# A change to a kernel

A Trainium2 kernel in raw Bass. Each change is traced through the code before it is run; then its result is given, and at the end why.

## The kernel

This version passes the check below. Parts that the changes do not touch are left out, as marked.

~~~python
from contextlib import ExitStack
import concourse.bass as bass
from concourse import mybir
F32 = mybir.dt.float32
BF16 = mybir.dt.bfloat16
I32 = mybir.dt.int32
I16 = mybir.dt.int16
ALU = mybir.AluOpType
ACT = mybir.ActivationFunctionType
AX = mybir.AxisListType
P = 128
HEADS = 8
GROUP = 8
SUB = GROUP // 2
STREAMS = 8
REC = 12
LO = 64
EPS = 1e-5
PAIRS = GROUP // 2
PEEL = 5
RING = 3
FRONT = PEEL * GROUP
PAD_BIAS = -3.0e38
FLOOR = -1.0e38
TINY = 1.0e-30
RESET_AT = 240
SEED = float(0x5F3759DF - (1 << 31))
WHOLE = 12582912.0
NO_COL = 1 << 20
def layer_kernel(nc, x, src, dst, edge_bias, Wq, bq, Wk, bk, Wv, bv, Wo, bo, ln1_g, ln1_b,
                 ln2_g, ln2_b, W1, b1, W2, b2, out):
    L, C = x.shape
    E = src.shape[0]
    HID = W1.shape[1]
    D = C // HEADS
    NT = L // P
    KT = C // P
    HT = HID // P
    HI = L // LO
    COLS = E // P
    STEPS = COLS // STREAMS
    SPI = STEPS // NT
    TB = COLS // P
    RPP = L // P
    NAREA = (E // GROUP + 6 * L) // PEEL
    NBLK = NAREA * PEEL
    SH = SUB * HEADS
    FOLD = P // SH
    PADN = 80
    SCALE = float(D) ** -0.5
# ... lines 51 to 54 left out
    srcT = nc.dram_tensor("srcT", [COLS, P], I16, kind="Internal").ap()
    hiT = nc.dram_tensor("hiT", [COLS, P], I16, kind="Internal").ap()
    records = nc.dram_tensor("records", [NBLK * GROUP, REC], F32, kind="Internal").ap()
    row_info = nc.dram_tensor("row_info", [L, 4], F32, kind="Internal").ap()
    row_key = nc.dram_tensor("row_key", [L], F32, kind="Internal").ap()
    n_groups = nc.dram_tensor("n_groups", [1, NT + 1], I32, kind="Internal").ap()
    q_rows = nc.dram_tensor("q_rows", [L, C], F32, kind="Internal").ap()
    x_rows = nc.dram_tensor("x_rows", [L, 2 * C], F32, kind="Internal").ap()
    kv = nc.dram_tensor("kv", [L, 2 * C], F32, kind="Internal").ap()
    blocks = records.rearrange("(n g) r -> n (g r)", g=GROUP)
    areas = records.rearrange("(n g) r -> n (g r)", g=FRONT)
    with ExitStack() as ctx:
        def sb(name, shape, dt=F32):
            return ctx.enter_context(nc.sbuf_tensor(name, shape, dt))
        def sem(name):
            return ctx.enter_context(nc.semaphore(name))
        HALF = GROUP * 2 * C
        region_a = sb("region_a", [P, RING * HALF])
        KV = [region_a[:, r * HALF:(r + 1) * HALF].rearrange("p (s c) -> p s c", s=GROUP) for r in range(RING)]
        pos_a = [0]
        def early(words):
            v = region_a[:, pos_a[0]:pos_a[0] + words]
            pos_a[0] += words
            return v
        edge_sb = early(COLS * HEADS)
        src_f, hi_f, lo_f = (early(COLS) for _ in range(3))
        int_a, int_b, dst_i = (early(COLS).bitcast(I32) for _ in range(3))
        x_in = early(C)
        srcb = [early(STREAMS * P // 2).bitcast(I16) for _ in range(2)]
# ... lines 84 to 88 left out
        used_early = pos_a[0]
        assert used_early <= RING * HALF
        region_b = sb("region_b", [P, KT * C + KT * HID + HT * C])
        Wqkv = region_b[:, 0:3 * KT * C].rearrange("p (w k n) -> p w k n", w=3, k=KT)
# ... lines 93 to 96 left out
        REGION_C = 17536
        region_c = sb("region_c", [P, REGION_C])
        pos_c = [0]
        def part(words):
            v = region_c[:, pos_c[0]:pos_c[0] + words]
            pos_c[0] += words
            return v
# ... lines 104 to 116 left out
        tri, triT = part(P), part(P)
        iota_i = part(P).bitcast(I32)
        deg, width, cum, blk, ones_lo, rid_f, key_w = (part(LO)[0:HI, :] for _ in range(7))
        deg_i, nb_i, rid_i = (part(LO)[0:HI, :].bitcast(I32) for _ in range(3))
        info_w = part(4 * LO)[0:HI, :].rearrange("h (l w) -> h l w", w=4)
        iota_f = part(P)
# ... lines 123 to 131 left out
        row_q = part(2 * C)
        rec_all = part(4 * FRONT * REC).rearrange("p (s r) -> p s r", r=REC)
        x_w = part(2 * C)
        turned_in, turned_out = part(C), part(C)
# ... lines 136 to 142 left out
        assert max(used_sort, pos_c[0]) <= REGION_C
        pos_i = [sb(f"pos_i{i}", [P, STREAMS], I32) for i in range(2)]
        part_i = sb("part_i", [P, 1], I32)
        part_f = sb("part_f", [P, 1])
        ident = sb("ident", [P, P])
        fold = sb("fold", [P, SH])
        quarter_f = sb("quarter_f", [P, 1])
        quarter_i = sb("quarter_i", [P, 1], I32)
        ones = sb("ones", [1, P])
        eps_t = sb("eps_t", [P, 1])
        offs = sb("offs", [HI, 1])
        ng_f = sb("ng_f", [NT, 1])
        ng_i = sb("ng_i", [NT, 1], I32)
        ln1_cols = sb("ln1_cols", [P, 2, KT])
        ln2_cols = sb("ln2_cols", [P, 2, KT])
# ... lines 158 to 168 left out
        row_l = sb("row_l", [P, 4])
        row_x = sb("row_x", [P, 1], I32)
        page = sb("page", [P, 1])
        past = sb("past", [P, 1])
        area_i = sb("area_i", [P, 1], I32)
        cols = [sb(f"cols{r}", [P, GROUP], I32) for r in range(RING)]
        out_idx = sb("out_idx", [P, 1], I32)
        sc = sb("sc", [P, GROUP + 1, HEADS])
        pr = sb("pr", [P, GROUP + 2, HEADS])
        m_run = sb("m_run", [P, HEADS])
        l_run = sb("l_run", [P, HEADS])
        l_inv = sb("l_inv", [P, HEADS])
        bank = [ctx.enter_context(nc.psum_tensor(f"bank{i}", [P, 512], F32)) for i in range(8)]
        count_ps = bank[0][0:HI, :]
        sel_ps = [bank[1], bank[6]]
        turn_ps = bank[2]
        rows_ps = bank[7][:, 0:NT * 4]
        qkv_ps = bank[3:6]
        scT_ps, sc_ps = bank[0][:, 0:2 * P], bank[0][:, 2 * P:2 * P + 2 * SH]
        vT_ps, acc_ps = bank[1], bank[7]
        wo_ps, y_ps = bank[3], bank[4]
        h_ps = bank[5:7]
        names = """kv00 kv01 kv02 kv03 kv10 kv11 kv12 kv13 kv20 kv21 kv22 kv23 more_loaded rec_loaded src_loaded edges_loaded weights_loaded consts_a pad_ready
            table_cleared keys_ready turned turned_sb turned_out onehots_free onehots_ready hist_done prefix_in
            prefix_out info_ready info_out keys_loaded srcb0 srcb1 srcb_used hit_ready g_done sel_free oh1_ready
            counted1 table_ready pos_ready rec_ready scat0 scat1 x_loaded stats1 std1 z1_ready z1_turned z1_sb x_out
            qkv_done qkv_sb qkv_out place_ready placed rows_ready ng_turned ng_ready ng_out phase1_dve phase1_act
            phase1_pe weights2 q_loaded xb_ready xb_loaded cols_ready row_ready prods_a prods_b scT_ready
            scT_sb_ready sc_summed sc_ready p_ready v_pair0 v_pair1 v_pair2 v_pair3 summed0 summed1 summed2 summed3 landed0 landed1 landed2 landed3 vT_sb_ready acc_ready acc_taken
            att_ready att_turned
            att_sb wo_done z2_ready z2_turned z2_sb h_done0 h_done1 h_act0 h_act1 h_ready0 h_ready1 y_done y_taken out_ready out_sent consts_c
            s_ready quiet restarted pool_held dve_held sp_held""".split()
        S = {n: sem(n) for n in names}
        SRCB = [S["srcb0"], S["srcb1"]]
        SCAT = [S["scat0"], S["scat1"]]
        DMA_COUNTS = [S[f"kv{r}{pair}"] for r in range(RING) for pair in range(PAIRS)] + [S["more_loaded"]]
        H_ACT, H_READY = [S["h_act0"], S["h_act1"]], [S["h_ready0"], S["h_ready1"]]
        H_DONE = [S["h_done0"], S["h_done1"]]
        LANDED = [S[f"landed{pair}"] for pair in range(PAIRS)]
        V_READY = [S[f"v_pair{pair}"] for pair in range(PAIRS)]
        SUMMED = [S[f"summed{pair}"] for pair in range(PAIRS)]
        PRODS = [S["prods_a"], S["prods_b"]]
        KVS = [[S[f"kv{h}{pair}"] for pair in range(PAIRS)] for h in range(RING)]
        block = ctx.enter_context(nc.Block())
        def load_count(eng, t):
            return eng.value_load(n_groups[0:1, bass.ds(t, 1)], min_val=3, max_val=NBLK)
        def tiles(eng):
            if eng.engine == mybir.EngineType.PE:
                return nc.Fori(0, NT, engines=[eng.engine], hint_back_edge=True)
            return nc.Fori(0, NT, engines=[eng.engine], head_slot={eng.engine: 0})
        def further(eng, n, body):
            with eng.If(n > 3):
                with nc.Fori(3, n, engines=[eng.engine], head_slot={eng.engine: 0} if eng.engine == mybir.EngineType.PE else None) as i:
                    body(i)
            eng.nop()
        @block.sync
        def _(sp):
# ... lines 226 to 236 left out
            for to, b in ((bo_all, bo), (b2_all, b2)):
                sp.dma_start(to, b.rearrange("(a n) -> a n", a=1).broadcast_to([P, C])).then_inc(S["weights_loaded"], 16)
            with nc.allow_non_contiguous_dma(reason="vectors of a few KB to columns"):
                for to, (g, b) in ((ln1_cols, (ln1_g, ln1_b)), (ln2_cols, (ln2_g, ln2_b))):
                    sp.dma_start(to[:, 0, :], g.rearrange("(k p) -> p k", p=P)).then_inc(S["weights_loaded"], 16)
                    sp.dma_start(to[:, 1, :], b.rearrange("(k p) -> p k", p=P)).then_inc(S["weights_loaded"], 16)
                sp.dma_start(b1_col[:, :], b1.rearrange("(k p) -> p k", p=P)).then_inc(S["weights_loaded"], 16)
            sp.wait_ge(S["turned_sb"], 2)
            for to, of in ((srcT, qx_row), (hiT, kv_row)):
                sp.dma_start(to.rearrange("(b c) e -> c b e", c=P),
                             of.bitcast(I16)[:, 0:COLS].rearrange("p (b e) -> p b e", b=TB)).then_inc(S["turned_out"], 16)
            sp.wait_ge(S["info_ready"], 1)
            sp.dma_start(row_info.rearrange("(h l) w -> h (l w)", h=HI),
# ... lines 250 to 258 left out
            def load_chunks(st, b):
                sp.wait_ge(S["srcb_used"], st + 1)
                sp.dma_start(srcb[b], chunk[bass.ds(st, 1), :].broadcast_to([P, STREAMS * P])).then_inc(SRCB[b], 16)
                sp.dma_start(hib[b], chunk_hi[bass.ds(st, 1), :].broadcast_to([HI, STREAMS * P])).then_inc(SRCB[b], 16)
            sp.dma_start(x_in, x[0:P, :]).then_inc(S["x_loaded"], 16)
            for b in range(2):
                load_chunks(b, b)
            with tiles(sp) as it:
                sp.wait_ge(S["xb_ready"], it + 1)
                sp.dma_start(x_rows[bass.ts(it, P), :], xb_row).then_inc(S["x_out"], 16)
                for j in range(2, SPI):
                    load_chunks(it * SPI + j, j % 2)
                with sp.If(it < NT - 1):
                    nxt = nc.s_assert_within(it + 1, 1, NT - 1, skip_runtime_bounds_check_because="the If has it < NT - 1")
                    nxt = sp.snap(nxt)
                    sp.wait_ge(S["z1_ready"], it + 1)
                    sp.dma_start(x_in, x[bass.ts(nxt, P), :]).then_inc(S["x_loaded"], 16)
                    for b in range(2):
                        load_chunks(nxt * SPI + b, b)
                sp.wait_ge(S["qkv_sb"], it * 3 + 3)
                sp.sem_inc(S["sp_held"], 1)
                sp.dma_start(q_rows[bass.ts(it, P), :], qx_row[:, 0:C]).then_inc(S["qkv_out"], 16)
                sp.dma_start(kv[bass.ts(it, P), :], kv_row).then_inc(S["qkv_out"], 16)
            with nc.allow_non_contiguous_dma(reason="one word a tile"):
                sp.wait_ge(S["ng_ready"], 1)
                sp.dma_start(n_groups[0:1, 0:NT].rearrange("a t -> t a"), ng_i[:, :]).then_inc(S["ng_out"], 16)
            sp.wait_ge(S["phase1_pe"], 1)
            sp.wait_ge(S["phase1_dve"], 1)
            sp.dma_start(Wo_sb, Wo.rearrange("(k p) n -> p k n", p=P)).then_inc(S["weights2"], 16)
            sp.dma_start(W1_sb, W1.rearrange("(k p) n -> p k n", p=P)).then_inc(S["weights2"], 16)
            sp.dma_start(W2_sb, W2.rearrange("(k p) n -> p k n", p=P)).then_inc(S["weights2"], 16)
            sp.wait_ge(S["ng_out"], 16)
            ring, since, need, n_resets = (sp.alloc_register(f"sp_{name}") for name in ("ring", "since", "need", "resets"))
            for r in (ring, since, need, n_resets):
                sp.reg_mov(r, 0)
            def arrived(r):
                if r == 0:
                    with sp.If(sp.snap(since) >= RESET_AT):
                        sp.reg_add(n_resets, n_resets, 1)
                        sp.sem_inc(S["quiet"], 1)
                        sp.wait_ge(S["restarted"], sp.snap(n_resets))
                        sp.sem_inc(S["sp_held"], 1)
                        sp.reg_mov(since, 0)
                        sp.reg_mov(need, 0)
                    sp.reg_add(since, since, 1)
                    sp.reg_add(need, need, 32)
                for pair in range(PAIRS):
                    sp.wait_ge(KVS[r][pair], sp.snap(need))
                    sp.sem_inc(LANDED[pair], 1)
                sp.reg_mov(ring, (r + 1) % RING)
            with tiles(sp) as t:
                n = load_count(sp, t)
                with sp.Fori(0, n) as i:
                    with sp.If(sp.snap(ring) < 1):
                        arrived(0)
                    with sp.Else():
                        with sp.If(sp.snap(ring) < 2):
                            arrived(1)
                        with sp.Else():
                            arrived(2)
        @block.gpsimd
        def _(pool):
            def hold(semaphore, value):
                pool.wait_ge(semaphore, value)
                pool.sem_inc(S["pool_held"], 1)
            pool.iota(iota_i[:, :], pattern=[[1, P]], base=0, channel_multiplier=0).then_inc(S["consts_a"], 1)
            pool.iota(part_i[:, :], pattern=[[0, 1]], base=0, channel_multiplier=1).then_inc(S["consts_a"], 1)
            pool.iota(rid_i[:, :], pattern=[[1, LO]], base=0, channel_multiplier=LO).then_inc(S["consts_a"], 1)
            pool.memset(pad_rec[:, :, 0:HEADS], PAD_BIAS).then_inc(S["pad_ready"], 1)
            pool.memset(pad_rec[:, :, HEADS:HEADS + 1].bitcast(I32), NO_COL).then_inc(S["pad_ready"], 1)
            pool.memset(pad_rec[:, :, HEADS + 1:REC], 0.0).then_inc(S["pad_ready"], 1)
            pool.memset(rec_w[0][:, :, HEADS + 1:REC], 0.0).then_inc(S["consts_c"], 1)
            pool.memset(rec_w[1][:, :, HEADS + 1:REC], 0.0).then_inc(S["consts_c"], 1)
            pool.memset(region_a[:, used_early:], 0.0).then_inc(S["consts_c"], 1)
            pool.wait_ge(S["consts_c"], 3)
            pool.memset(hib_rest, 0.0).then_inc(S["consts_c"], 1)
            pool.wait_ge(S["consts_c"], 4)
            pool.wait_ge(S["table_cleared"], 16 * (NBLK * GROUP // (P * PADN)))
            with tiles(pool) as it:
                for j in range(SPI):
                    hold(S["pos_ready"], it * SPI + j + 1)
                    hold(S["rec_ready"], it * SPI + j + 1)
                    for s in range(STREAMS):
                        pool.indirect_dma_start(records, bass.IndirectOffsetOnAxis(ap=pos_i[j % 2][:, s:s + 1], axis=0),
                                                rec_w[j % 2][:, s, :], None).then_inc(SCAT[j % 2], 16)
            for h in range(2):
                pool.wait_ge(SCAT[h], 16 * STREAMS * STEPS // 2)
            pool.wait_ge(S["qkv_out"], 32 * NT)
            pool.wait_ge(S["x_out"], 16 * NT)
            pool.wait_ge(S["phase1_dve"], 1)
            pool.wait_ge(S["phase1_act"], 1)
            pool.wait_ge(S["ng_out"], 16)
            pool.wait_ge(S["phase1_pe"], 1)
            pool.wait_ge(S["rows_ready"], 1)
            names = "groups now ring side off page_left late pages since n_resets n_late n_row n_sent n_x count".split()
            groups, now, ring, side, off, page_left, late, pages, since, n_resets, n_late, n_row, n_sent, n_x, count = (
                pool.alloc_register(f"pool_{name}") for name in names)
            for r in (groups, ring, side, off, late, pages, since, n_resets, n_late, n_row, n_sent, n_x):
                pool.reg_mov(r, 0)
            pool.reg_mov(now, 1)
            def take_rows(to, of):
                pool.tensor_copy(to, of).then_inc(S["row_ready"], 1)
                pool.reg_add(n_row, n_row, 1)
                hold(S["row_ready"], pool.snap(n_row))
            def load_tile(u):
                pool.indirect_dma_start(rec_all[:, u * FRONT:(u + 1) * FRONT, :].rearrange("p s r -> p (s r)"), None, areas,
                                        bass.IndirectOffsetOnAxis(ap=row_w[:, 1:2].bitcast(I32), axis=0)).then_inc(S["rec_loaded"], 16)
                pool.indirect_dma_start(row_q[:, u * C:(u + 1) * C], None, q_rows,
                                        bass.IndirectOffsetOnAxis(ap=row_w[:, 0:1].bitcast(I32), axis=0)).then_inc(S["q_loaded"], 16)
            def load_x(u):
                take_rows(row_x[:, :], tile_row(u)[:, 0:1])
                pool.indirect_dma_start(x_w, None, x_rows, bass.IndirectOffsetOnAxis(ap=row_x[:, 0:1], axis=0)).then_inc(S["xb_loaded"], 16)
            def send(u):
                pool.indirect_dma_start(out, bass.IndirectOffsetOnAxis(ap=out_idx[:, 0:1], axis=0), s_all[:, u * C:(u + 1) * C], None).then_inc(S["out_sent"], 16)
            def tile_row(u):
                return row_all[:, u, :].rearrange("p a w -> p (a w)").bitcast(I32)
            def late_page(t):
                take_rows(row_l[:, :].bitcast(I32), tile_row(bass.ds(t, 1)))
                with pool.If(pool.snap(pages) > 0):
                    pool.tensor_scalar(page[:, :], page[:, :], 1.0, None, ALU.add).then_inc(S["row_ready"], 1)
                with pool.Else():
                    pool.memset(page[:, :], 1.0).then_inc(S["row_ready"], 1)
                pool.reg_add(pages, pages, 1)
                pool.reg_add(n_row, n_row, 1)
                hold(S["row_ready"], pool.snap(n_row))
                pool.tensor_scalar(past[:, :], row_l[:, 2:3], page[:, 0:1], float(NAREA - 1), ALU.is_le, ALU.mult).then_inc(S["row_ready"], 1)
                pool.reg_add(n_row, n_row, 1)
                hold(S["row_ready"], pool.snap(n_row))
                pool.tensor_scalar(area_i[:, :], row_l[:, 1:2].bitcast(I32), page[:, 0:1], past[:, 0:1], ALU.add, ALU.max).then_inc(S["row_ready"], 1)
                pool.reg_add(n_row, n_row, 1)
                hold(S["row_ready"], pool.snap(n_row))
                pool.reg_add(n_late, n_late, 1)
                def load(at):
                    pool.indirect_dma_start(rec_all[:, at * FRONT:(at + 1) * FRONT, :].rearrange("p s r -> p (s r)"), None, areas,
                                            bass.IndirectOffsetOnAxis(ap=area_i[:, 0:1], axis=0)).then_inc(S["more_loaded"], 16)
                with pool.If(pool.snap(late) > 0):
                    load(3)
                with pool.Else():
                    load(2)
                hold(S["more_loaded"], pool.snap(n_late) * 16)
                pool.reg_mov(off, pool.snap(pool.snap(late) + 2 * FRONT))
                pool.reg_mov(late, pool.snap(pool.snap(late) * -1 + FRONT))
                pool.reg_mov(page_left, PEEL)
            def reset():
                with pool.If(pool.snap(since) >= RESET_AT):
                    pool.reg_add(n_resets, n_resets, 1)
                    hold(S["quiet"], pool.snap(n_resets))
                    pool.drain()
                    pool.dma_reset(range(DMA_COUNTS[0].num, DMA_COUNTS[-1].num + 1))
                    pool.sem_clear(range(DMA_COUNTS[0].num, DMA_COUNTS[-1].num + 1))
                    pool.reg_mov(n_late, 0)
                    pool.reg_mov(since, 0)
                    pool.drain().then_inc(S["restarted"], 1)
                pool.reg_add(since, since, 1)
            def gathers(r):
                if r == 0:
                    reset()
                hold(V_READY[0], now)
                pool.tensor_copy(cols[r][:, :], rec_all[:, bass.ds(pool.snap(off, min_val=0, max_val=4 * FRONT - GROUP), GROUP), HEADS].bitcast(I32)
                                 ).then_inc(S["cols_ready"], 1)
                hold(S["cols_ready"], now)
                for s in range(GROUP):
                    if s and s % 2 == 0:
                        hold(V_READY[s // 2], now)
                    pool.indirect_dma_start(KV[r][:, s, :], None, kv, bass.IndirectOffsetOnAxis(ap=cols[r][:, s:s + 1], axis=0),
                                            bounds_check=L - 1, oob_is_err=False).then_inc(KVS[r][s // 2], 16)
                pool.reg_mov(ring, (r + 1) % RING)
            def tail_rows(t):
                with pool.If(t > 3):
                    pool.reg_add(n_sent, n_sent, 1)
                    hold(S["out_ready"], pool.snap(n_sent))
                    with pool.If(pool.snap(side) > 0):
                        send(1)
                    with pool.Else():
                        send(0)
                with pool.If(t > 1):
                    pool.reg_add(n_x, n_x, 1)
                    hold(S["s_ready"], pool.snap(n_x))
                    load_x(bass.ds(pool.snap(nc.s_assert_within(t - 2, 0, NT - 3, skip_runtime_bounds_check_because="the If has t > 1")), 1))
                pool.nop()
            def next_tile(t):
                with pool.If(t < NT - 1):
                    hold(S["q_loaded"], t * 16 + 16)
                    coming = pool.snap(nc.s_assert_within(t + 1, 1, NT - 1, skip_runtime_bounds_check_because="the If has t < NT - 1"))
                    take_rows(row_w[:, :].bitcast(I32), tile_row(bass.ds(coming, 1)))
                    with pool.If(pool.snap(side) > 0):
                        load_tile(0)
                    with pool.Else():
                        load_tile(1)
                    pool.reg_mov(count, load_count(pool, coming))
                pool.nop()
            take_rows(row_w[:, :].bitcast(I32), tile_row(slice(0, 1)))
            load_tile(0)
            pool.reg_mov(count, load_count(pool, 0))
            with tiles(pool) as t:
                n = pool.snap(count, min_val=3, max_val=NBLK)
                pool.reg_mov(off, pool.snap(pool.snap(side) * FRONT))
                pool.reg_mov(page_left, PEEL)
                pool.reg_mov(late, 0)
                pool.reg_mov(pages, 0)
                hold(S["rec_loaded"], t * 16 + 16)
                with pool.Fori(0, n) as i:
                    with pool.If(pool.snap(page_left) < 1):
                        late_page(t)
                    with pool.If(pool.snap(ring) < 1):
                        gathers(0)
                    with pool.Else():
                        with pool.If(pool.snap(ring) < 2):
                            gathers(1)
                        with pool.Else():
                            gathers(2)
                    pool.reg_add(now, now, 1)
                    pool.reg_add(off, off, GROUP)
                    pool.reg_sub(page_left, page_left, 1)
                    with pool.If(pool.snap(i) == 1):
                        tail_rows(t)
                    with pool.If(pool.snap(i) == 2):
                        next_tile(t)
                pool.reg_mov(side, pool.snap(pool.snap(side) * -1 + 1))
            hold(S["out_ready"], NT - 3)
            send(NT % 2)
            hold(S["s_ready"], NT - 1)
            load_x(slice(NT - 2, NT - 1))
            hold(S["s_ready"], NT)
            load_x(slice(NT - 1, NT))
            for k in range(NT - 2, NT + 1):
                hold(S["out_ready"], k)
                send((k - 1) % 2)
            pool.wait_ge(S["out_sent"], 16 * NT)
        @block.scalar
        def _(act):
            for i, to in enumerate((qx_row, kv_row)):
                for b0 in range(0, TB, 4):
                    w = min(4, TB - b0) * P
                    act.wait_ge(S["turned"], i * ((TB + 3) // 4) + b0 // 4 + 1)
                    last = act.copy(to.bitcast(I16)[:, b0 * P:b0 * P + w], bank[2 * i + b0 // 4][:, 0:w])
                last.then_inc(S["turned_sb"], 1)
            act.wait_ge(S["consts_c"], 2)
            act.wait_ge(S["edges_loaded"], 32)
            act.wait_ge(S["weights_loaded"], 16 * 13)
            act.wait_ge(S["info_ready"], 1)
            with tiles(act) as it:
                def table(j):
                    st = it * SPI + j
                    act.wait_ge(S["counted1"], st + 1)
                    act.wait_ge(S["g_done"], st)
                    act.copy(table_sb, count_ps).then_inc(S["table_ready"], 1)
                def fill(j):
                    st = it * SPI + j
                    act.wait_ge(SCAT[j % 2], (it * (SPI // 2) + j // 2) * 16 * STREAMS)
                    act.copy(rec_w[j % 2][:, :, 0:HEADS],
                             edge_sb[:, bass.ds(st * (STREAMS * HEADS), STREAMS * HEADS)].rearrange("p (s h) -> p s h", s=STREAMS)
                             )
                    act.copy(rec_w[j % 2][:, :, HEADS:HEADS + 1].rearrange("p s o -> p (s o)").bitcast(I32),
                             dst_i[:, bass.ds(st * STREAMS, STREAMS)]).then_inc(S["rec_ready"], 1)
                act.wait_ge(S["stats1"], it + 1)
                act.activation(std[:, :], mv[:, 1:2], ACT.Sqrt, bias=eps_t[:, :]).then_inc(S["std1"], 1)
# ... lines 516 to 533 left out
            act.wait_ge(S["ng_out"], 16)
            groups, now, at, was, count, older = (act.alloc_register(f"act_{n}") for n in ("groups", "now", "at", "was", "count", "older"))
            act.reg_mov(was, 0)
            act.reg_mov(older, 0)
            act.reg_mov(groups, 0)
            act.reg_mov(now, 1)
            act.reg_mov(at, 0)
            for sem_of in ("v_pair0", "v_pair3"):
                act.sem_inc(S[sem_of], RING)
            act.sem_inc(S["vT_sb_ready"], 1)
            def take_scT():
                act.wait_ge(S["scT_ready"], now)
                act.wait_ge(S["sc_summed"], groups)
                act.copy(scT_sb, scT_ps).then_inc(S["scT_sb_ready"], 1)
            def take_vT():
                act.wait_ge(SUMMED[3], now)
                act.wait_ge(S["acc_ready"], groups)
                act.copy(vT_sb, vT_ps[:, :]).then_inc(S["vT_sb_ready"], 1)
            def exponents():
                act.wait_ge(S["sc_ready"], now)
                act.activation(pr[:, 0:GROUP + 1, :], sc[:, :, :], ACT.Exp).then_inc(S["p_ready"], 1)
                act.drain()
            def weigh(pair, reg, freed, t=None, first=False):
                v_part = region_a[:, bass.ds(act.snap(reg, min_val=0, max_val=(RING - 1) * HALF), HALF)].rearrange("p (s c) -> p s c", s=GROUP)
                act.wait_ge(SUMMED[pair], freed)
                for s in (2 * pair, 2 * pair + 1):
                    if s == 1:
# ... lines 561 to 563 left out
                        else:
                            take_vT()
                    for hd in range(HEADS):
                        of = slice(hd * D, (hd + 1) * D)
                        last = act.activation(vw[:, s, of], v_part[:, s, C + hd * D:C + (hd + 1) * D], ACT.Copy, scale=pr[:, s + 1, hd:hd + 1])
                last.then_inc(V_READY[pair], 1)
            def turn_att(k):
                act.wait_ge(S["att_turned"], k)
                act.copy(attT, turn_ps[:, :]).then_inc(S["att_sb"], 1)
            def turn_z2(k):
                act.wait_ge(S["z2_turned"], k + 1)
                for c in range(KT):
                    last = act.activation(z2T[:, c * P:(c + 1) * P], turn_ps[:, c * P:(c + 1) * P], ACT.Identity,
                                          bias=ln2_cols[:, 1, c:c + 1], scale=ln2_cols[:, 0, c:c + 1])
                last.then_inc(S["z2_sb"], 1)
            def hidden(k, a):
                if a == 0:
                    act.wait_ge(S["y_done"], k)
                act.wait_ge(H_DONE[a], k)
                for c in range(HT // 2):
                    ps = h_ps[a][:, c * P:(c + 1) * P]
                    half_b = b1_half[:, a * HT // 2 + c:a * HT // 2 + c + 1]
                    act.activation(hT[:, a * HID // 2 + c * P:a * HID // 2 + (c + 1) * P], ps, ACT.Identity, bias=half_b, scale=0.5)
                    last = act.activation(ps, ps, ACT.Tanh, bias=half_b, scale=0.5)
                last.then_inc(H_ACT[a], 1)
            def body(t, i):
                if i is not None:
                    with act.If(act.snap(i) == 1):
                        with act.If(t > 1):
                            act.reg_add(older, older, 1)
                            turn_z2(act.snap(older))
                        act.nop()
# ... lines 596 to 602 left out
                exponents()
                weigh(0, at, now, t, i is None)
                if i is not None:
                    with act.If(act.snap(i) == 1):
# ... lines 607 to 611 left out
                    with act.If(act.snap(i) == 2):
                        with act.If(t > 1):
                            hidden(act.snap(older), 1)
                        act.nop()
                act.reg_add(groups, groups, 1)
                act.reg_add(now, now, 1)
                act.reg_mov(was, at)
                act.reg_mov(at, act.snap(act.snap(act.snap(at) + HALF) % (RING * HALF)))
            with tiles(act) as t:
                act.reg_mov(count, load_count(act, t))
                body(t, None)
                with act.Fori(1, act.snap(count, min_val=3, max_val=NBLK)) as i:
                    body(t, i)
            weigh(3, was, groups)
# ... lines 626 to 634 left out
        def _(dve):
            def hold(semaphore, value):
                dve.wait_ge(semaphore, value)
                dve.sem_inc(S["dve_held"], 1)
            dve.wait_ge(S["consts_a"], 3)
            dve.tensor_copy(iota_f[:, :], iota_i[:, :])
# ... lines 641 to 666 left out
            def one_hots(b, c0):
                dve.tensor_tensor(hi_oh[b][:, :, :], hi_f[:, bass.ds(c0, STREAMS)].unsqueeze(2).broadcast_to([P, STREAMS, HI]),
                                  iota_f[:, 0:HI].unsqueeze(1).broadcast_to([P, STREAMS, HI]), ALU.is_equal)
                return dve.tensor_tensor(lo_oh[b][:, :, :], lo_f[:, bass.ds(c0, STREAMS)].unsqueeze(2).broadcast_to([P, STREAMS, LO]),
                                         iota_f[:, 0:LO].unsqueeze(1).broadcast_to([P, STREAMS, LO]), ALU.is_equal)
            with dve.Fori(0, STEPS // 2) as i:
# ... lines 673 to 697 left out
            dve.drain()
            dve.tensor_scalar(start_tab[:, 0, :], blk[:, :], float(FRONT), None, ALU.mult)
            dve.drain()
            for s in range(1, STREAMS):
# ... lines 702 to 713 left out
            def hits(b, n):
                dve.wait_ge(SRCB[b], n * 32)
                dve.tensor_scalar(hitT[b], hib[b], part_f[0:HI, 0:1], None, ALU.is_equal).then_inc(S["hit_ready"], 1)
            hits(0, 1)
            with tiles(dve) as it:
                def step(j):
# ... lines 720 to 729 left out
                    for s in range(STREAMS):
                        last = dve.scalar_tensor_tensor(eq[:, s * P:(s + 1) * P], srcb[b][:, s * P:(s + 1) * P],
                                                        src_f[:, bass.ds(st * STREAMS + s, 1)], tri[:, :],
                                                        ALU.is_equal, ALU.mult, accum_out=rank_w[:, s:s + 1])
                    last.then_inc(S["srcb_used"], 1)
# ... lines 735 to 746 left out
                dve.tensor_tensor(xb_row[:, 0:C], x_in, bo_all, ALU.add)
                dve.tensor_tensor(xb_row[:, C:2 * C], x_in, b2_all, ALU.add).then_inc(S["xb_ready"], 1)
                step(0)
                dve.wait_ge(S["std1"], it + 1)
# ... lines 751 to 754 left out
                step(1)
                dve.tensor_scalar(greater, keys_all, key_col[:, bass.ds(it, 1)], 0.0, ALU.is_gt, ALU.add, accum_out=rank_f)
                dve.drain()
                dve.tensor_scalar(rank_t, rank_f, 1.0 / P, 0.5 / P - 0.5, ALU.mult, ALU.add)
# ... lines 759 to 765 left out
                dve.scalar_tensor_tensor(tile_info[:, :, :], iota_f[:, 0:NT].unsqueeze(2).broadcast_to([P, NT, 4]), rank_t,
                                         info_sb[:, bass.ds(it, 1), :].broadcast_to([P, NT, 4]), ALU.is_equal, ALU.mult).then_inc(S["place_ready"], 1)
                for j in range(2, SPI):
                    step(j)
            dve.wait_ge(S["placed"], NT)
            rows_in = rows_ps.rearrange("p (t w) -> p t w", w=4)
            dve.tensor_copy(widest, rows_in[:, :, 3])
            dve.tensor_copy(row_all[:, :, 0:2].bitcast(I32), rows_in[:, :, 0:2])
            dve.tensor_copy(row_all[:, :, 2:4], rows_in[:, :, 2:4])
            dve.drain().then_inc(S["rows_ready"], 1)
# ... lines 776 to 781 left out
            dve.wait_ge(S["qkv_out"], 32 * NT)
            groups, now, at, was, off, front, page_left, late, count, q_at, older, oldest, sent, bias_at = (dve.alloc_register(f"dve_{n}") for n in (
                "groups", "now", "at", "was", "off", "front", "page_left", "late", "count", "q_at", "older", "oldest", "sent", "bias_at"))
            for r in (groups, at, was, off, front, late, q_at, older, oldest, sent):
                dve.reg_mov(r, 0)
            dve.reg_mov(now, 1)
            for sem_of in ("v_pair1", "v_pair2"):
                dve.sem_inc(S[sem_of], RING)
            dve.sem_inc(S["s_ready"], 1)
            dve.sem_inc(S["acc_taken"], 2)
            def slots(reg):
                return region_a[:, bass.ds(dve.snap(reg, min_val=0, max_val=(RING - 1) * HALF), HALF)].rearrange("p (s c) -> p s c", s=GROUP)
            def heads(ap):
                return ap.rearrange("p (h d) -> p h d", h=HEADS)
            def products():
                q = row_q[:, bass.ds(dve.snap(q_at, min_val=0, max_val=C), C)]
                kv_in = slots(at)
                dve.wait_ge(S["scT_ready"], groups)
                for pair in range(PAIRS):
                    of = slice(2 * pair, 2 * pair + 2)
                    dve.wait_ge(LANDED[pair], now)
                    last = dve.tensor_tensor(prods[:, of, :], kv_in[:, of, 0:C],
                                             q.unsqueeze(1).broadcast_to([P, 2, C]), ALU.mult)
                    if pair % 2:
                        last.then_inc(PRODS[pair // 2], 1)
            def weigh():
                kv_in = slots(was)
                dve.wait_ge(S["p_ready"], groups)
                for s in range(2, GROUP - 2, 2):
                    dve.wait_ge(SUMMED[s // 2], groups)
                    dve.tensor_tensor(vw[:, s:s + 2, :].rearrange("p s (h d) -> p s h d", h=HEADS),
                                      kv_in[:, s:s + 2, C:2 * C].rearrange("p s (h d) -> p s h d", h=HEADS),
                                      pr[:, s + 1:s + 3, :].unsqueeze(3).broadcast_to([P, 2, HEADS, D]),
                                      ALU.mult).then_inc(V_READY[s // 2], 1)
            def scale():
                dve.wait_ge(S["acc_ready"], groups)
                dve.tensor_tensor(heads(acc_ps[:, :]), heads(acc_ps[:, :]), pr[:, 0, :].unsqueeze(2).broadcast_to([P, HEADS, D]),
                                  ALU.mult).then_inc(S["acc_taken"], 1)
            def add_weights():
                dve.tensor_tensor(pr[:, GROUP + 1, :], l_run[:, :], pr[:, 0, :], ALU.mult)
                dve.drain()
                dve.tensor_reduce(l_run[:, :], pr[:, 1:GROUP + 2, :].rearrange("p s h -> p h s"), AX.X, ALU.add)
            def first_weights():
                dve.tensor_reduce(l_run[:, :], pr[:, 1:GROUP + 1, :].rearrange("p s h -> p h s"), AX.X, ALU.add)
            def finish(k):
                dve.tensor_scalar(l_inv[:, :], l_run[:, :], TINY, None, ALU.max)
                dve.drain()
                dve.reciprocal(l_inv[:, :], l_inv[:, :])
                dve.drain()
                dve.wait_ge(S["z2_turned"], k)
                dve.wait_ge(S["acc_ready"], groups)
                dve.tensor_tensor(heads(att), heads(acc_ps[:, :]), l_inv[:, :].unsqueeze(2).broadcast_to([P, HEADS, D]), ALU.mult).then_inc(S["att_ready"], 1)
                dve.drain().then_inc(S["acc_taken"], 1)
            def softmax(bias):
                dve.wait_ge(S["sc_summed"], groups)
                dve.tensor_tensor(sc[:, 1:GROUP + 1, :], sc_ps.rearrange("p (s h) -> p s h", s=GROUP), bias, ALU.add)
                dve.drain()
                dve.tensor_reduce(m_run[:, :], sc[:, :, :].rearrange("p s h -> p h s"), AX.X, ALU.max)
                dve.drain()
                dve.tensor_tensor(sc[:, :, :], sc[:, :, :], m_run[:, :].unsqueeze(1).broadcast_to([P, GROUP + 1, HEADS]),
                                  ALU.subtract).then_inc(S["sc_ready"], 1)
                dve.drain()
            def silu(k, a):
                of = slice(a * HID // 2, (a + 1) * HID // 2)
                dve.wait_ge(H_ACT[a], k)
                dve.scalar_tensor_tensor(hT[:, of], h_ps[a][:, :], 1.0, hT[:, of], ALU.add, ALU.mult).then_inc(H_READY[a], 1)
            def summed(reg):
                return s_all[:, bass.ds(dve.snap(reg, min_val=0, max_val=C), C)]
            def last_norm(k, u, s_w):
                dve.wait_ge(S["y_done"], k + 1)
                dve.tensor_tensor(s_w, s_w, y_ps[:, :], ALU.add).then_inc(S["y_taken"], 1)
                dve.drain()
                dve.bn_stats(stats[:, :], s_w)
                dve.drain()
                dve.bn_aggr(mv[:, 2:4], stats[:, :])
                dve.drain()
                inverse_root(1)
                dve.tensor_copy(out_idx[:, :], row_all[:, u, 0].bitcast(I32))
                dve.tensor_scalar(s_w, s_w, mv[:, 2:3], rstd[:, 1:2], ALU.subtract, ALU.mult)
                dve.drain().then_inc(S["out_ready"], 1)
            def inverse_root(of):
                dve.tensor_scalar(var_w[:, :], mv[:, 2 * of + 1:2 * of + 2], EPS, None, ALU.add)
                dve.drain()
                dve.tensor_scalar(root[:, :].bitcast(I32), var_w[:, :].bitcast(I32), -0.5, SEED, ALU.mult, ALU.add)
                for three in (3.0, 12.0, 768.0):
                    dve.drain()
                    dve.scalar_tensor_tensor(root_t[:, :], root[:, :], var_w[:, 0:1], root[:, :], ALU.mult, ALU.mult)
                    dve.drain()
                    dve.scalar_tensor_tensor(root[:, :], root_t[:, :], -three, root[:, :], ALU.add, ALU.mult)
                dve.drain()
                dve.tensor_scalar(rstd[:, of:of + 1], root[:, :], 2.0 ** -13, None, ALU.mult)
                dve.drain()
            def middle(k):
                dve.wait_ge(S["xb_loaded"], k * 16)
                dve.wait_ge(S["wo_done"], k)
                dve.tensor_tensor(z2, wo_ps[:, :], x_w[:, 0:C], ALU.add)
                dve.drain()
                dve.bn_stats(stats[:, :], z2)
                dve.drain()
                dve.bn_aggr(mv[:, 0:2], stats[:, :])
                dve.drain()
                inverse_root(0)
                dve.tensor_scalar(z2n, z2, mv[:, 0:1], rstd[:, 0:1], ALU.subtract, ALU.mult).then_inc(S["z2_ready"], 1)
            def residual(s_w):
                dve.tensor_tensor(s_w, z2, x_w[:, C:2 * C], ALU.add).then_inc(S["s_ready"], 1)
                dve.drain()
# ... lines 888 to 964 left out
            def half(u):
                return s_all[:, (u % 2) * C:(u % 2 + 1) * C]
# ... lines 967 to 984 left out
        def _(pe):
# ... lines 986 to 994 left out
            pe.sem_inc(S["srcb_used"], 2)
            def count(b):
                for s in range(STREAMS):
                    last = pe.matmul(count_ps[:, s * LO:(s + 1) * LO], hi_oh[b][:, s, :], lo_oh[b][:, s, :],
                                     start=False, stop=True, skip_group_check=True)
                return last
            with pe.Fori(0, STEPS // 2) as i:
                for b in range(2):
                    pe.wait_ge(S["onehots_ready"], i * 2 + b + 1)
                    count(b).then_inc(S["onehots_free"], 1)
            pe.wait_ge(S["onehots_free"], STEPS + 2)
            pe.sem_inc(S["hist_done"], 1)
# ... lines 1007 to 1014 left out
            with tiles(pe) as it:
                def place():
                    pe.wait_ge(S["place_ready"], it + 1)
                    pe.matmul(rows_ps, place_oh, tile_info[:, :, :].rearrange("p t w -> p (t w)"), start=False, stop=True,
                              skip_group_check=True).then_inc(S["placed"], 1)
                def step(j):
# ... lines 1021 to 1030 left out
                    if j == 2:
                        place()
                    count(b).then_inc(S["counted1"], 1)
                def project(w):
                    pe.wait_ge(S["qkv_sb"], it * 3)
                    pe.matmul(qkv_ps[w][:, :], ones[:, :], bias3[:, w * C:(w + 1) * C], start=True, stop=False)
                    for c in range(KT):
                        last = pe.matmul(qkv_ps[w][:, :], zT1[:, c * P:(c + 1) * P], Wqkv[:, w, c, :],
                                         start=False, stop=c == KT - 1)
                    last.then_inc(S["qkv_done"], 1)
# ... lines 1041 to 1056 left out
            pe.sem_inc(S["phase1_pe"], 1)
# ... lines 1058 to 1069 left out
            def sum_d(a):
                if a == 0:
                    pe.wait_ge(S["scT_sb_ready"], groups)
                    pe.wait_ge(S["sc_ready"], groups)
                pe.wait_ge(PRODS[a], now)
                for i in range(D // FOLD):
                    last = pe.matmul(scT_ps[:, a * P:(a + 1) * P], prod_cols[:, i, a * SH:(a + 1) * SH], ident[:, :],
                                     start=i == 0, stop=i == D // FOLD - 1, is_transpose=True)
                if a == 1:
                    last.then_inc(S["scT_ready"], 1)
            def turn_scores():
                pe.wait_ge(S["scT_sb_ready"], now)
                for a in range(2):
                    last = pe.matmul(sc_ps[:, a * SH:(a + 1) * SH], scT_sb[:, a * P:(a + 1) * P], fold[:, :], start=True, stop=True)
                last.then_inc(S["sc_summed"], 1)
            def sum_v(pair):
                if pair == 0:
                    pe.wait_ge(S["vT_sb_ready"], groups)
                pe.wait_ge(V_READY[pair], ahead)
                for s in (2 * pair, 2 * pair + 1):
                    for c in range(KT):
                        last = pe.matmul(vT_ps[:, c * P:(c + 1) * P], vw[:, s, c * P:(c + 1) * P], ident[:, :],
                                         start=s == 0 and c == 0, stop=s == GROUP - 1, is_transpose=True,
                                         skip_group_check=True)
                last.then_inc(SUMMED[pair], 1)
            def turn_sum(first=False):
                pe.wait_ge(S["vT_sb_ready"], groups)
                pe.wait_ge(S["acc_taken"], groups)
                for c in range(KT):
                    last = pe.matmul(acc_ps[:, c * P:(c + 1) * P], vT_sb[:, c * P:(c + 1) * P], ident[:, :],
                                     start=first and c == 0, stop=c == KT - 1, is_transpose=True, skip_group_check=True)
                last.then_inc(S["acc_ready"], 1)
            def turn_att(k):
                pe.wait_ge(S["att_ready"], k)
                for c in range(KT):
                    last = pe.transpose(turn_ps[:, c * P:(c + 1) * P], att[:, c * P:(c + 1) * P], ident[:, :])
                last.then_inc(S["att_turned"], 1)
            def out_proj(k):
                pe.wait_ge(S["weights2"], 48)
                pe.wait_ge(S["att_sb"], k)
                for c in range(KT):
                    last = pe.matmul(wo_ps[:, :], attT[:, c * P:(c + 1) * P], Wo_sb[:, c, :], start=c == 0, stop=c == KT - 1)
                last.then_inc(S["wo_done"], 1)
            def turn_z2(k):
                pe.wait_ge(S["z2_ready"], k)
                for c in range(KT):
                    last = pe.transpose(turn_ps[:, c * P:(c + 1) * P], z2n[:, c * P:(c + 1) * P], ident[:, :])
                last.then_inc(S["z2_turned"], 1)
            def up(k, a):
                if a == 0:
                    pe.wait_ge(S["z2_sb"], k)
                for m in range(a * HT // 2, (a + 1) * HT // 2):
                    for c in range(KT):
                        last = pe.matmul(h_ps[m // 4][:, (m % 4) * P:(m % 4 + 1) * P], W1_sb[:, c, m * P:(m + 1) * P],
                                         z2T[:, c * P:(c + 1) * P], start=c == 0, stop=c == KT - 1)
                last.then_inc(H_DONE[a], 1)
            def down(k, a):
                pe.wait_ge(H_READY[a], k)
                if a == 0:
                    pe.wait_ge(S["y_taken"], k)
                for m in range(a * HT // 2, (a + 1) * HT // 2):
                    last = pe.matmul(y_ps[:, :], hT[:, m * P:(m + 1) * P], W2_sb[:, m, :], start=m == 0, stop=m == HT - 1)
                if a == 1:
                    last.then_inc(S["y_done"], 1)
# ... lines 1134 to 1207 left out
_INS = ["x", "src", "dst", "edge_attr_8"] + ["L0_gnn_" + n for n in (
    "Wq", "bq", "Wk", "bk", "Wv", "bv", "Wo", "bo", "ln1_g", "ln1_b", "ln2_g", "ln2_b", "W1", "b1", "W2", "b2")]
def kernel(**inputs):
# ... lines 1211 to 1216 left out
    for name in _INS:
        a = _np.ascontiguousarray(inputs[name])
        arrays[f"in_{name}_dram"] = a
        args.append(nc.dram_tensor(f"in_{name}_dram", a.shape, _mybir.dt.from_np(a.dtype), kind="ExternalInput").ap())
    shape = inputs["x"].shape
    args.append(nc.dram_tensor("out_0_dram", shape, _mybir.dt.float32, kind="ExternalOutput").ap())
# ... lines 1223 to 1226 left out
~~~

## The check

Each version is built for the chip and then run in the instruction-level simulator with its race detector on. The run must end, and the outputs must be finite and agree with the reference within bounds. A version can fail by a data race, a semaphore race, a deadlock, NaN or inf, wrong values, a read of memory that it has not written, or a refusal by the build. The simulator fills memory that was never written with NaN and refuses most reads of bytes that still belong to an earlier tile. The race detector takes semaphore waits and drains, with what follows from them, as order. Queue order serves between TensorE's matmuls and transposes, except in the row-tile case below; on another engine it does not order a compute instruction's write after an earlier compute instruction's read, whatever the distance. It also counts as data races, when nothing orders them, two engines on one PSUM bank and 32-partition quadrant, reads included; two matmuls from different row tiles of one tiling mode into one bank and quadrant; and two Pool instructions in which different Q7 cores both read or both write the same 16 partitions, the cores being counted from each operand's start partition. A wait on an engine's compute instruction covers its earlier compute instructions. Most reads of SBUF or PSUM bytes last written under another tensor's name are refused, padding included.

## Change 1, to the kernel above

~~~diff
--- before.py
+++ after.py
@@ -350,10 +350,10 @@
             pool.wait_ge(S["ng_out"], 16)
             pool.wait_ge(S["phase1_pe"], 1)
             pool.wait_ge(S["rows_ready"], 1)
-            names = "groups now ring side off page_left late pages since n_resets n_late n_row n_sent n_x count".split()
-            groups, now, ring, side, off, page_left, late, pages, since, n_resets, n_late, n_row, n_sent, n_x, count = (
+            names = "groups now ring side off page_left late pages since n_resets n_late n_row n_sent n_x count ahead left".split()
+            groups, now, ring, side, off, page_left, late, pages, since, n_resets, n_late, n_row, n_sent, n_x, count, ahead, left = (
                 pool.alloc_register(f"pool_{name}") for name in names)
-            for r in (groups, ring, side, off, late, pages, since, n_resets, n_late, n_row, n_sent, n_x):
+            for r in (groups, ring, side, off, late, pages, since, n_resets, n_late, n_row, n_sent, n_x, ahead):
                 pool.reg_mov(r, 0)
             pool.reg_mov(now, 1)
             def take_rows(to, of):
@@ -410,16 +410,26 @@
                     pool.reg_mov(since, 0)
                     pool.drain().then_inc(S["restarted"], 1)
                 pool.reg_add(since, since, 1)
+            def take_cols(r, of):
+                pool.tensor_copy(cols[r][:, :], rec_all[:, bass.ds(pool.snap(of, min_val=0, max_val=4 * FRONT - GROUP), GROUP), HEADS].bitcast(I32)
+                                 ).then_inc(S["cols_ready"], 1)
             def gathers(r):
                 if r == 0:
                     reset()
                 hold(V_READY[0], now)
-                pool.tensor_copy(cols[r][:, :], rec_all[:, bass.ds(pool.snap(off, min_val=0, max_val=4 * FRONT - GROUP), GROUP), HEADS].bitcast(I32)
-                                 ).then_inc(S["cols_ready"], 1)
+                with pool.If(pool.snap(ahead) < 1):
+                    take_cols(r, off)
                 hold(S["cols_ready"], now)
+                pool.reg_mov(ahead, 0)
                 for s in range(GROUP):
                     if s and s % 2 == 0:
                         hold(V_READY[s // 2], now)
+                    if s == GROUP - 2:
+                        with pool.If(pool.snap(page_left) > 1):
+                            with pool.If(pool.snap(left) > 1):
+                                pool.reg_add(ahead, off, GROUP)
+                                take_cols((r + 1) % RING, ahead)
+                                pool.reg_mov(ahead, 1)
                     pool.indirect_dma_start(KV[r][:, s, :], None, kv, bass.IndirectOffsetOnAxis(ap=cols[r][:, s:s + 1], axis=0),
                                             bounds_check=L - 1, oob_is_err=False).then_inc(KVS[r][s // 2], 16)
                 pool.reg_mov(ring, (r + 1) % RING)
@@ -457,6 +467,7 @@
                 pool.reg_mov(late, 0)
                 pool.reg_mov(pages, 0)
                 hold(S["rec_loaded"], t * 16 + 16)
+                pool.reg_mov(left, count)
                 with pool.Fori(0, n) as i:
                     with pool.If(pool.snap(page_left) < 1):
                         late_page(t)
@@ -470,6 +481,7 @@
                     pool.reg_add(now, now, 1)
                     pool.reg_add(off, off, GROUP)
                     pool.reg_sub(page_left, page_left, 1)
+                    pool.reg_sub(left, left, 1)
                     with pool.If(pool.snap(i) == 1):
                         tail_rows(t)
                     with pool.If(pool.snap(i) == 2):
~~~

### Trace

1. The diff, hunk by hunk.
 - Registers: adds `ahead` and `left` on Pool; `ahead` starts at 0.
 - `take_cols(r, of)`: the old copy from `rec_all` column `HEADS` into `cols[r]`, with the `cols_ready` increment.
 - `gathers`: the copy at the head runs only if `ahead < 1`, then `ahead` becomes 0. At `s == GROUP - 2` = 6 a copy into `cols[(r + 1) % RING]` is issued early if `page_left > 1` and `left > 1`.
 - Tile head: `left` takes `count`.
 - Loop tail: `left` falls by one per group.

2. Registers. `reg_mov(left, count)` copies one register to another, as `act.reg_mov(was, at)` does. `next_tile` rewrites `count` at i = 2, after `left` was taken, so `left` keeps this tile's number. `reg_add(ahead, off, GROUP)` gives the address, and the copy is emitted before `ahead` becomes the flag 1. No address leaks into the flag, because the `reg_mov` follows in the same If.

3. Do the flag and the count stay in step? Take n = 7.
 - i = 0: page_left 5, left 7; the head copy makes `cols_ready` 1, and the early copy makes it 2.
 - i = 1: flag 1, no head copy, `hold(S["cols_ready"], 2)`; the early copy makes it 3.
 - i = 4: page_left 1, no early copy.
 - i = 5: `late_page`, then a head copy.
 - i = 6: left 1, so no early copy after it, and the next tile starts with flag 0.

 One increment per group remains. The wait for `now` precedes the copy that makes `now + 1`, so no later increment can meet it. No semaphore race is seen here.

4. Is the early source right? With page_left > 1, `off + 8` is the next block in the same area. On side 0 the offsets are 0, 8, 16, 24, 32, and the early one reaches at most 32. In the last late area it reaches 120 + 32 = 152, which equals `4 * FRONT - GROUP`. The bound holds.

5. Can a DMA overwrite the source while an early copy is pending? At i = 2, `next_tile` loads the other side of `rec_all`, while the pending copy for i = 3 reads the current side or nothing. The other side's copies were all waited for in the previous tile by `hold(S["cols_ready"], now)`. `late_page` runs with page_left 0, and the preceding group had page_left 1 and issued no early copy. The source is ordered.

6. Reset. At r == 0 with `since >= 240`, `reset` waits for `quiet`, drains and clears only the `kv..` semaphores and `more_loaded`. `cols_ready` is outside that range, and a copy already made in `cols[0]` survives. SP raises `quiet` after its earlier groups have landed, and the new copy does not gate those. No cycle arises.

7. Now the destination. Who read `cols[(r + 1) % RING]` last? The slot for group now + 1 was used by group now - 2, through eight indirect DMAs with `ap=cols[r][:, s:s + 1]`. Before the change, the copy for group now overwrote the slot of group now - 3, behind `hold(V_READY[0], now)`. `act.sem_inc(S[sem_of], RING)` gives that semaphore 3 at the start, so value `now` means that group now - 3 was weighed. That weighing follows `sc_ready`, hence products over all four LANDED pairs, hence completion of all its gathers.

8. What do the holds before the early copy establish? At s = 6 they are `V_READY[0..3] >= now`, which again concern the weighing of group now - 3. The slot needs group now - 2. In steady state, DVE `weigh()` uses `was` and `groups`, so it runs in the body of the following group; if `products()` precedes it, LANDED for now - 2 is implied. The DVE body is left out, so this cannot be settled from the printed lines.

9. The first trips do not depend on that body. Group 1 (r = 0) issues eight DMAs indexed by `cols[0]`. Group 2 (r = 1) uses `cols[1]`, and group 3 (r = 2) uses `cols[2]`. All four V_READY semaphores start at RING = 3: pairs 0 and 3 from ScalarE, 1 and 2 from VectorE. So the holds for now = 1, 2, 3 pass without any group having landed. In group 3 at s = 6, `take_cols((2 + 1) % 3, ahead)` writes `cols[0]`. Page_left is 3, and left is n - 2, so the copy runs if n is at least 4.

10. Is n at least 4 in the first tile? `greater` uses `ALU.is_gt` on keys, so rank 0 has the largest key, which points to the widest rows in tile 0. The graph's size is not printed, but the minimum of 3 is only a floor. A width of 4 or more in the widest tile is likely.

11. Does anything else order group 1's DMAs before that write? After i = 1, `tail_rows(0)` fails both Ifs, `t > 3` and `t > 1`. `next_tile` comes after group 3. `reset` is not due. Pool waits on no KVS semaphore. SP waits on them and raises LANDED, which Pool never reads.

12. Could `hold(S["cols_ready"], 3)` close it? It covers earlier Pool engine work, perhaps including the issue of group 1's DMAs. A DMA's own completion is another event: the Trainium skill's DMA page says that its full semaphore increment is what shows the data has landed, and that completion does not follow issue. If the index read were counted only as descriptor work on the Q7 cores, this wait could cover it. The Trainium skill does not say exactly when the offsets are consumed. The kernel elsewhere orders index overwrites behind DMA completion: `q_loaded` before `row_w` is rewritten, `more_loaded` before `area_i`, and three `cols` slots tied to landed groups. Read as part of the DMA, the offsets in `cols[0]` race with the copy.

13. Other outcomes. In time the copy would probably come after descriptor generation, so the values may well be right; the unordered pair is what counts. Operands are int32 SBUF on Pool, as before, so the build has nothing new to refuse. The extra registers are two.

14. Weighing. Addressing, counting, page limits and reset close. The remaining fault is the early write of `cols[0]` in group 3 against group 1's gathers, where the preset of 3 on V_READY makes every hold vacuous. The forecast is a data race there; the doubt is whether the offset read lasts beyond the Pool instruction.

Verdict before the run: it fails with a data race (chance of passing: 28 in 100).

### Result

The version failed with a data race.

~~~text
RaceCondition: Single-core race (core 0)
WRITE(cols0) without proper synchronization with prior op READ(cols0) that updates kv00 to 16, but this WRITE only waited on kv00 >= 0.
Prior Instruction I-664 :  PL DMACopy out=[dt.float32@region_a_set:[[24576, 128], [1, 1024]]] in=[dt.float32@kv_set:[[1024, 4096], [1, 1024]], dt.int32@cols0_set:[[8, 128], [1, 1]], R[Pool_val_4095_662]] queue=qPoolDynamic mode=Copy oob_is_err=False cce_op=AluOpType.bypass single_packet=False ant_dge_precooked=False  update:S[kv00]+=16
Current Instruction I-859 :  PL TensorCopy out=[dt.int32@cols0_set:[[8, 128], [1, 8]]] in=[dt.int32@region_c_set:R[Pool_tmp_866][[17536, 128], [12, 8]]]  update:S[cols_ready]++1
~~~

## Trying a fix

Steps 7 to 12 found this: I-859 is the early `take_cols` into `cols0`, and I-664 an indexed gather from `cols0` that raises `kv00` to 16, of which the write had waited for only 0. A repair that keeps the early copy and the three `cols` slots must carry the landing of group `now - 2` to Pool before that copy.

~~~diff
--- before.py
+++ after.py
@@ -198,5 +198,5 @@
             att_ready att_turned
             att_sb wo_done z2_ready z2_turned z2_sb h_done0 h_done1 h_act0 h_act1 h_ready0 h_ready1 y_done y_taken out_ready out_sent consts_c
-            s_ready quiet restarted pool_held dve_held sp_held""".split()
+            s_ready quiet restarted pool_held dve_held sp_held cols_free""".split()
         S = {n: sem(n) for n in names}
         SRCB = [S["srcb0"], S["srcb1"]]
@@ -292,4 +292,5 @@
             for r in (ring, since, need, n_resets):
                 sp.reg_mov(r, 0)
+            sp.sem_inc(S["cols_free"], RING - 1)
             def arrived(r):
                 if r == 0:
@@ -306,4 +307,5 @@
                     sp.wait_ge(KVS[r][pair], sp.snap(need))
                     sp.sem_inc(LANDED[pair], 1)
+                sp.sem_inc(S["cols_free"], 1)
                 sp.reg_mov(ring, (r + 1) % RING)
             with tiles(sp) as t:
@@ -428,4 +430,5 @@
                         with pool.If(pool.snap(page_left) > 1):
                             with pool.If(pool.snap(left) > 1):
+                                hold(S["cols_free"], now)
                                 pool.reg_add(ahead, off, GROUP)
                                 take_cols((r + 1) % RING, ahead)
~~~

`cols_free` starts at 2 and rises once per group after SP has waited for all four pairs, so value `now` means that group `now - 2` landed. Only SP increments it, in order, so no uncounted increment races. SP needs nothing from the waiting Pool to land that group, and the reset comes earlier on Pool, so no cycle is seen. The risks are one more semaphore and a fault hidden behind the first; neither seems large. Chance of passing: 86 in 100.

The patched version passed the check.

The run confirms the added wait, and the patched version was not run on a chip. The patch cures the fault: SP raises `cols_free` only after all eight gathers of a group have landed, which is what the slot's reuse needs. The early copy stays, but Pool now waits there for group `now - 2`, and the last two gathers of group `now` wait with it. No other printed place needs mending.

## Why change 1 failed

The rule comes from the message: for the checker, a DMA's read of its offsets ends at that DMA's semaphore. In the passing kernel the head copy reused group `now - 3`'s slot, and `hold(V_READY[0], now)` proved that group weighed, hence landed. Harm on a chip is unclear: the DMA page says the Q7 cores build the descriptors, which does not settle when they finish reading the offsets.

The trace in hindsight. The forecast was right. Steps 7 and 9 decided it and hold. The result settles step 12's doubt: the checker counts the offset read as lasting until the DMA's semaphore, so the `cols_ready` wait does not cover it. It also bears on step 10, a guess resting on unprinted keys and graph size: the early copy did run into `cols[0]`, so some tile had at least 4 groups. Step 8 leaves the steady state open because the VectorE body is left out; the message does not settle that, and in the patched version the added hold makes it immaterial. Step 3 leaves out that group i = 5 of n = 7, with `left` 2, also copies early; the count stays in step all the same.

To carry over. When a ring slot's write is moved one group earlier, recount which group last used the slot and whether the waits, presets included, prove that group's DMAs complete, counting the read of their offset operand too.
